# A change to a kernel

A Trainium2 kernel in raw Bass. Each change is traced through the code before it is run; then its result is given, and at the end why.

## The inputs

The reference program's inputs, by name, type and shape:

~~~text
L0_attn_a_x: float32 [16, 256, 128]
L0_attn_a_w_qkv: float32 [384, 128]
L0_attn_a_b_qkv: float32 [384]
L0_attn_a_w_out: float32 [128, 128]
L0_attn_a_b_out: float32 [128]
L0_attn_a_omega: float32 [2, 16, 8, 32]
L0_attn_a_quad_nodes: float32 [2]
L0_attn_a_quad_weights: float32 [2]
L0_attn_b_ln_g: float32 [128]
L0_attn_b_ln_b: float32 [128]
L0_attn_b_in_proj_w: float32 [512, 128]
L0_attn_b_conv_w: float32 [256, 1, 4]
L0_attn_b_conv_b: float32 [256]
L0_attn_b_x_proj_w: float32 [40, 256]
L0_attn_b_dt_proj_w: float32 [256, 8]
L0_attn_b_dt_proj_b: float32 [256]
L0_attn_b_A_log: float32 [256, 16]
L0_attn_b_D: float32 [256]
L0_attn_b_out_proj_w: float32 [128, 256]
L0_attn_b_glu_w: float32 [256, 128]
L0_attn_b_glu_b: float32 [256]
L0_ffn_w_gate: float32 [352, 128]
L0_ffn_w_up: float32 [352, 128]
L0_ffn_w_down: float32 [128, 352]
~~~

## The kernel

This version passes the check below. Parts that the changes do not touch are left out, as marked.

~~~python
from contextlib import ExitStack
from copy import copy
import concourse.bass as bass
from concourse import mybir
ALU = mybir.AluOpType
ACT = mybir.ActivationFunctionType
AXIS = mybir.AxisListType
F32 = mybir.dt.float32
BF16 = mybir.dt.bfloat16
U32 = mybir.dt.uint32
P = 128
C = 128
BATCH, SEQ = 16, 256
SEQS = 2
TILES = SEQS * SEQ // P
TOK = SEQS * SEQ
GROUPS = BATCH // SEQS
HEADS, HD = 16, 8
NODES, FEAT = 2, 32
PAIRS = HEADS // 2
PH = NODES * FEAT
HALF = HEADS // 2
CE = HD + 1
CR = HALF * CE
CHUNKS = SEQ // P
HID = 352
FP4_BLOCK = 16
HCH = [(0, 128), (128, 128), (256, 96)]
INNER, STATES, TAPS, RANK = 256, 16, 4, 8
DT = INNER // P
SLOTS = SEQS * PAIRS
PARTS = 3
BC = 2 * STATES
LN_EPS = 1e-5
EXP_LOW, EXP_HIGH = 2.0611536224385579e-09, 4.8516519540979028e+08
EXPONENT = 0x7F800000
ROUND = 1.5 * 2.0 ** 22
STATE_BUFFERS = 3
S_BUFFERS = 3
QKV_BANKS = [2, 3, 1, 0]
assert SLOTS == STATES
class Group:
    def __init__(self, register, offset):
        self.register, self.offset = register, offset
    def times(self, factor, plus):
        constant = self.offset * factor + plus
        return constant if self.register is None else self.register * factor + constant
class Turn:
    def __init__(self, register, i):
        offset = 0 if register is not None else i
        self.new, self.mid, self.old = [Group(register, offset - k) for k in range(3)]
        self.is_first = i == 0
        self.is_draining = i == GROUPS
        self.is_last = i == GROUPS + 1
        self.has_new = i < GROUPS
        self.has_mid = 1 <= i <= GROUPS
        self.has_old = i >= 2
class Events:
    def __init__(self, sem, per_group, unit):
        self.sem, self.per_group, self.unit = sem, per_group, unit
    def at(self, group, n):
        return group.times(self.per_group * self.unit, (2 * self.per_group + n) * self.unit)
def build(nc, x_in, w_qkv_t, b_qkv, w_out_t, b_out, omega_t, nodes, weights, ln_g, ln_b, in_wx_t,
# ... lines 64 to 66 left out
    def sb(name, shape, dtype=F32):
        return ctx.enter_context(nc.sbuf_tensor(name, shape, dtype))
    def sem(name):
        return ctx.enter_context(nc.semaphore(name))
    every_event = []
    def events(name, per_group, unit=1):
        e = Events(sem(name), per_group, unit)
        every_event.append(e)
        return e
    with ctx:
        bank = ctx.enter_context(nc.psum_tensor("bank", [P, 8, 512], F32))
# ... lines 78 to 170 left out
        scaled = sem("weights_scaled")
        class Norm:
            def __init__(self, name):
                self.stats = sb(name + "_stats", [P, TILES, 6])
                self.mean_var = sb(name + "_mv", [P, TILES, 2])
                self.rstd = sb(name + "_rstd", [P, TILES])
                self.counted = events(name + "_counted", 1)
                self.var = events(name + "_var", 1)
                self.eps = events(name + "_eps", 1)
                self.dev = events(name + "_rstd_ready", 1)
                self.normed = events(name + "_normed", TILES)
        class Quant:
            def __init__(self, name, n, rounded, magic):
                self.n, self.blocks = n, n // FP4_BLOCK
                self.scale = sb(name + "_scale", [P, self.blocks])
                self.inv = sb(name + "_inv", [P, self.blocks])
                self.rounded = rounded[:, 0:n]
                self.magic = magic[:, 0:n]
        class Ffn:
            def __init__(self, name, first_bank, result):
                self.bank = first_bank
                self.out = result
                self.reused = True
                self.norm = Norm(name + "_ln")
                self.xq = sb(name + "_xq", [P, TILES * C])
                self.xqt = sb(name + "_xqt", [P, TOK])
                rounded = sb(name + "_rounded", [P, 2 * HID])
                magic = sb(name + "_magic", [P, 2 * HID])
                self.quant_x = Quant(name + "_qx", TILES * C, rounded, magic)
                self.tanh = self.h = self.hq = sb(name + "_h", [P, 2, HID])
                self.ht = sb(name + "_ht", [P, 2, 3, P])
                self.quant_h = Quant(name + "_qh", 2 * HID, rounded, magic)
                self.steps = events(name + "_vector_steps", 7 + 2 * 7)
                self.x_rounded = events(name + "_x_rounded", 1)
                self.xq_done = events(name + "_xq", 1)
                self.xt_ps = events(name + "_xt_in_psum", 1)
                self.xt = events(name + "_xt", 1)
                self.gates_ps = events(name + "_gates_in_psum", 2)
                self.gu_ps = events(name + "_gate_up_in_psum", 2)
                self.tanh_done = events(name + "_tanh", 2)
                self.gu_used = events(name + "_gate_up_used", 2)
                self.h_lifted = events(name + "_h_plus_magic", 2)
                self.h_rounded = events(name + "_h_rounded", 2)
                self.hq_done = events(name + "_hq", 2)
                self.ht_ps = events(name + "_ht_in_psum", 2)
                self.ht_done = events(name + "_ht", 2)
                self.down_ps = events(name + "_down_in_psum", 2)
                self.result = events(name + "_result", 2)
        norm_a = Norm("a_ln")
        norm_o = Norm("b_outer_ln")
        norm_i = Norm("b_inner_ln")
        ffn_a = Ffn("a_ffn", 0, bank[:, 2:4, HID:HID + C])
        ffn_b = Ffn("b_ffn", 4, bank[:, 6, 0:2 * C].rearrange("p (t c) -> p t c", c=C))
        ffn_b_aside = copy(ffn_b)
        ffn_b_aside.bank, ffn_b_aside.out = ffn_a.bank, ffn_a.out
        ffn_b_last = copy(ffn_b_aside)
        ffn_b_last.tanh = ffn_b_last.h = ffn_b_last.hq = ffn_a.h
        ffn_b_last.ht, ffn_b_last.quant_h, ffn_b_last.reused = ffn_a.ht, ffn_a.quant_h, False
        late = Group(None, GROUPS - 2)
        x_loaded = events("x_loaded", 1, 16)
        stored = events("stored", 1, 16)
        residual = events("a_residual_plus_bias", 1)
        xnt_ps = events("a_xnt_in_psum", 1)
        xnt = events("a_xnt", 1)
        qkv_ps = events("a_qkv_in_psum", TILES)
        qk_done = events("a_qk_biased", TILES)
        v_done = events("a_v_biased", TILES)
        squared = events("a_squared", 1)
        sumsq = events("a_sum_of_squares", 1)
        sumsq_max = events("a_sum_guarded", 1)
        norm_log = events("a_log_of_sum", 1)
        rnorm_rough = events("a_rnorm_before_newton", 1)
        newton = events("a_newton_steps", 3)
        rnorm_done = events("a_rnorm", 1)
        zn_done = events("a_zn", SEQS)
        znt_ps = events("a_znt_in_psum", SEQS)
        znt_done = events("a_znt", SEQS)
        proj_ps = events("a_proj_in_psum", SLOTS)
        exp_done = events("a_exp", SLOTS)
        sq_done = events("a_proj_squared", SLOTS)
        clipped = events("a_exp_clipped", SLOTS)
        feat_done = events("a_features", SLOTS)
        s_ps = events("a_scores_in_psum", SLOTS)
        s_diag_done = events("a_scores_masked", SLOTS)
        s_cross_done = events("a_scores_cross", SLOTS)
        ctx_ps = events("a_context_in_psum", SLOTS)
        ctx_t_done = events("a_context_t", SEQS)
        ctx_tok_ps = events("a_context_by_token_in_psum", SEQS)
        den_steps = events("a_denominator_steps", 2 * SEQS)
        att_done = events("a_attention", SEQS)
        att_t_ps = events("a_attention_t_in_psum", 1)
        att_t_done = events("a_attention_t", 1)
        proj_out_ps = events("a_out_proj_in_psum", 1)
        x1_done = events("a_x1", 1)
        xskip_done = events("b_x_plus_skip", 1)
        xnt_b_ps = events("b_xnt_in_psum", 1)
        xnt_b_done = events("b_xnt", 1)
        xp_ps = events("b_x_in_psum", DT)
        tapped_done = events("b_x_times_taps", DT)
        conv_steps = events("b_conv_sums", DT * (TAPS - 1))
        half_x_done = events("b_half_x", DT)
        tanh_x_done = events("b_tanh_x", DT)
        u_done = events("b_u", DT)
        z_ps = events("b_z_in_psum", DT)
# ... lines 275 to 309 left out
        def tiles_of(dram, group):
            start = group.times(TILES, 0)
            rows = dram[start:start + TILES] if group.register is None else dram[bass.ds(start, TILES)]
            return rows.rearrange("j p c -> p j c")
        def turns(engine, body):
            body(Turn(None, 0))
            body(Turn(None, 1))
            with engine.Fori(2, GROUPS) as i:
                body(Turn(i, 2))
            body(Turn(None, GROUPS))
            body(Turn(None, GROUPS + 1))
        carried = sem("waits_carried")
        def carry_wait(engine):
            engine.sem_inc(carried, 1)
        block = ctx.enter_context(nc.Block())
        @block.sync
        def _(sp):
# ... lines 327 to 333 left out
            for e in every_event:
                if e is not x_loaded:
                    sp.sem_inc(e.sem, 2 * e.per_group * e.unit)
            sp.dma_start(wnat[:, 0:2 * P].rearrange("p (k c) -> p k c", k=2),
# ... lines 338 to 345 left out
            def load_x(group):
                sp.wait_ge(norm_a.normed.sem, norm_a.normed.at(group, 0))
                carry_wait(sp)
                sp.wait_ge(residual.sem, residual.at(group, 0))
                carry_wait(sp)
                sp.dma_start(xa[:], tiles_of(x_tiles, group)).then_inc(x_loaded.sem, 16)
            def load(dst, src):
                sp.dma_start(dst, src).then_inc(loaded, 16)
# ... lines 354 to 369 left out
            def store_out(group):
                sp.wait_ge(ffn_b.result.sem, ffn_b.result.at(group, 2))
                carry_wait(sp)
                sp.dma_start(tiles_of(out_tiles, group), x4[:]).then_inc(stored.sem, 16)
# ... lines 374 to 382 left out
        def _(pool):
# ... lines 384 to 429 left out
            def scale_hidden(f, group, pair):
                q = f.quant_h
                pool.wait_ge(f.h_lifted.sem, f.h_lifted.at(group, pair + 1))
                pool.tensor_tensor(q.rounded, q.rounded, q.magic, ALU.subtract).then_inc(
                    f.h_rounded.sem, 1)
                pool.wait_ge(f.h_rounded.sem, f.h_rounded.at(group, pair + 1))
                pool.wait_ge(f.ht_ps.sem, f.ht_ps.at(group, pair))
                pool.tensor_tensor(
                    blocks(f.hq[:].rearrange("p t n -> p (t n)")),
                    blocks(q.rounded), across(q.scale[:], q.blocks), ALU.mult).then_inc(
                        f.hq_done.sem, 1)
            def read_out(group, s):
                pool.wait_ge(state_done.sem, state_done.at(group, s + 1))
# ... lines 443 to 448 left out
            def attention_rest(turn, k):
                new, mid = turn.new, turn.mid
                if turn.has_new and k == 0:
                    deviation(norm_a, new)
                if turn.has_mid and k == 2:
                    deviation(ffn_a.norm, mid)
                if turn.has_new and k == 3:
                    if turn.is_first:
                        pool.wait_ge(loaded, 16 * LOADS)
                    pool.wait_ge(x_loaded.sem, x_loaded.at(new, 1))
                    pool.wait_ge(x1_done.sem, x1_done.at(mid, 1))
                    pool.tensor_tensor(
                        xab[:], xa[:], bout[:].unsqueeze(1).broadcast_to([P, TILES, C]), ALU.add
                    ).then_inc(residual.sem, 1)
                if turn.has_mid and k in (8, 12):
                    scale_hidden(ffn_a, mid, (k - 8) // 4)
                if turn.is_last and k in (2, 6):
                    scale_hidden(ffn_b_aside, late, (k - 2) // 4)
                if turn.has_new and k == 9:
                    pool.wait_ge(rnorm_rough.sem, rnorm_rough.at(new, 1))
                    pool.tensor_tensor(newton_t[:], rnorm[:], rnorm[:], ALU.mult).then_inc(
                        newton.sem, 1)
                    pool.wait_ge(newton.sem, newton.at(new, 1))
                    pool.tensor_tensor(newton_t[:], newton_t[:], sumsq_qk[:], ALU.mult).then_inc(
                        newton.sem, 1)
                    pool.wait_ge(newton.sem, newton.at(new, 2))
                    carry_wait(pool)
                    pool.tensor_scalar(newton_t[:], newton_t[:], -0.5, 1.5, ALU.mult, ALU.add
                                       ).then_inc(newton.sem, 1)
                    pool.wait_ge(newton.sem, newton.at(new, 3))
                    pool.tensor_tensor(rnorm[:], rnorm[:], newton_t[:], ALU.mult).then_inc(
                        rnorm_done.sem, 1)
                if turn.has_mid and k == 15:
                    deviation(norm_o, mid)
# ... lines 483 to 547 left out
            def body(turn):
# ... lines 549 to 554 left out
                if turn.is_last:
                    scale_hidden(ffn_b, turn.old, 0)
                    scale_hidden(ffn_b_last, turn.old, 1)
            turns(pool, body)
        @block.scalar
        def _(act):
            def features_in(ga, s):
                act.wait_ge(proj_ps.sem, proj_ps.at(ga, s + 1))
                act.wait_ge(feat_done.sem, feat_done.at(ga, s - 1))
                act.activation(expf[:, s % 2], bank[:, 0], ACT.Exp,
                                           bias=minus_s[:], scale=root2s[:]).then_inc(
                                               exp_done.sem, 1)
                act.activation(sqf[:, s % 2], bank[:, 0], ACT.Square).then_inc(sq_done.sem, 1)
# ... lines 568 to 577 left out
            def c_out(gb, s):
                act.wait_ge(bc_ps.sem, bc_ps.at(gb, s + 1))
                act.wait_ge(read_done.sem, read_done.at(gb, max(s + 1 - STATE_BUFFERS, 0)))
                act.activation(c_row[:, s % STATE_BUFFERS], bank[:, 5], ACT.Copy).then_inc(c_row_done.sem, 1)
            def cross(ga, s):
                act.wait_ge(s_diag_done.sem, s_diag_done.at(ga, s + 1))
                act.wait_ge(ctx_ps.sem, ctx_ps.at(ga, max(s + 1 - S_BUFFERS, 0)))
                act.activation(s_sb[:, s % S_BUFFERS, :, P:SEQ], bank[:, 1:3, P:SEQ], ACT.Copy).then_inc(
                    s_cross_done.sem, 1)
            def context_t(group, b):
                act.wait_ge(ctx_ps.sem, ctx_ps.at(group, PAIRS * (b + 1)))
                act.wait_ge(ctx_tok_ps.sem, ctx_tok_ps.at(group, b))
                act.activation(ctx_t[:], bank[0:CR, 3], ACT.Copy).then_inc(ctx_t_done.sem, 1)
            def ffn_tanh(f, group, pair):
                act.wait_ge(f.gates_ps.sem, f.gates_ps.at(group, pair + 1))
                if f.reused:
                    act.wait_ge(f.gu_used.sem, f.gu_used.at(group, pair))
                act.activation(f.tanh[:], bank[:, f.bank:f.bank + 2, 0:HID], ACT.Tanh, scale=0.5
                               ).then_inc(f.tanh_done.sem, 1)
            def ffn_ht(f, group, pair):
                act.wait_ge(f.ht_ps.sem, f.ht_ps.at(group, pair + 1))
                act.activation(
                    f.ht[:, :, 0:2], bank[:, f.bank:f.bank + 2, 0:2 * P].rearrange(
                        "p b (k t) -> p b k t", t=P), ACT.Copy)
                act.activation(f.ht[0:96, :, 2], bank[0:96, f.bank:f.bank + 2, 2 * P:3 * P],
                               ACT.Copy).then_inc(f.ht_done.sem, 1)
            def attention_rest(turn, k):
                new, mid = turn.new, turn.mid
                if turn.has_mid and k == 0:
                    act.wait_ge(att_t_ps.sem, att_t_ps.at(mid, 1))
                    act.activation(att_t[:], bank[:, 0], ACT.Copy).then_inc(att_t_done.sem, 1)
                if turn.has_new and k == 2:
                    act.wait_ge(xnt_ps.sem, xnt_ps.at(new, 1))
                    act.activation(xnt_a[:], bank[:, 0], ACT.Copy).then_inc(xnt.sem, 1)
                if turn.has_new and k == 4:
                    for t in range(TILES):
                        act.wait_ge(qkv_ps.sem, qkv_ps.at(new, t + 1))
                        act.activation(qk[:, t], bank[:, QKV_BANKS[t], 0:2 * C], ACT.Copy
                                       ).then_inc(qk_done.sem, 1)
                        act.activation(
                            vext[:, t].rearrange("p g (h e) -> p g h e", e=CR + CE)[:, :, :, 0:HD],
                            bank[:, QKV_BANKS[t], 2 * C:3 * C].rearrange(
                                "p (g h d) -> p g h d", g=2, d=HD), ACT.Copy).then_inc(
                                    v_done.sem, 1)
                if turn.has_new and k == 5:
                    act.wait_ge(qk_done.sem, qk_done.at(new, TILES))
                    act.activation(qk_sq[:].rearrange("p k t -> p (k t)"),
                                   qk[:].rearrange("p t c -> p (t c)"), ACT.Square).then_inc(squared.sem, 1)
                if turn.has_mid and k == 5:
                    act.wait_ge(ffn_a.xt_ps.sem, ffn_a.xt_ps.at(mid, 1))
                    act.activation(ffn_a.xqt[:], bank[:, 0], ACT.Copy).then_inc(ffn_a.xt.sem, 1)
                if turn.has_mid and k in (6, 11):
                    ffn_tanh(ffn_a, mid, (k - 6) // 5)
                if turn.is_last and k in (0, 5):
                    ffn_tanh(ffn_b_aside, late, k // 5)
                if turn.is_last and k in (3, 7):
                    ffn_ht(ffn_b_aside, late, (k - 3) // 4)
                if turn.has_new and k == 7:
                    act.wait_ge(sumsq_max.sem, sumsq_max.at(new, 1))
                    act.activation(rnorm[:], sumsq_qk[:], ACT.Ln).then_inc(norm_log.sem, 1)
                    act.wait_ge(norm_log.sem, norm_log.at(new, 1))
                    act.activation(rnorm[:], rnorm[:], ACT.Exp, scale=-0.5).then_inc(
                        rnorm_rough.sem, 1)
                if turn.has_new and k == 12:
                    for b in range(SEQS):
                        act.wait_ge(znt_ps.sem, znt_ps.at(new, b + 1))
                        act.activation(
                            znt[:, b], bank[:, 3].rearrange("p (k t) -> p k t", k=2), ACT.Copy
                        ).then_inc(znt_done.sem, 1)
                if turn.has_mid and k in (9, 13):
                    ffn_ht(ffn_a, mid, (k - 9) // 4)
            def mixer_rest(turn, k):
                mid, old = turn.mid, turn.old
                if turn.is_first and k == 1:
                    act.wait_ge(loaded, 16 * LOADS)
                    act.activation(neg_a[:], neg_a[:], ACT.Exp).then_inc(exp_a, 1)
                if turn.is_first and k == DERIVED:
                    act.wait_ge(turned, 1)
                    act.activation(wgate[:], bank[:, 4, 0:HID], ACT.Copy).then_inc(copied, 1)
                    act.activation(wup[:], bank[:, 5, 0:HID], ACT.Copy).then_inc(copied, 1)
                    act.activation(wdown[:, 0:2], bank[:, 6, 0:2 * P].rearrange("p (k c) -> p k c", c=P),
                                   ACT.Copy, scale=0.5).then_inc(copied, 1)
                    act.activation(wdown[0:96, 2], bank[0:96, 6, 2 * P:3 * P], ACT.Copy, scale=0.5
                                   ).then_inc(copied, 1)
                if turn.has_old and k == 1:
                    act.wait_ge(mix_ps.sem, mix_ps.at(old, 1))
                    act.activation(mix_t[:], bank[:, 6], ACT.Gelu).then_inc(gelu_done.sem, 1)
                if turn.has_mid and k == 2:
                    act.wait_ge(xnt_b_ps.sem, xnt_b_ps.at(mid, 1))
                    act.activation(
                        xnt_b[:], bank[:, 4], ACT.Identity, scale=lng[:], bias=lnb[:]).then_inc(xnt_b_done.sem, 1)
                if turn.has_old and k == 2:
                    act.wait_ge(glu_ps.sem, glu_ps.at(old, 1))
                    act.activation(gate_t, bank[:, 7], ACT.Tanh, scale=0.5, bias=bglu[:, 1:2]
                                   ).then_inc(gate_tanh_done.sem, 1)
                if turn.has_mid and k in (3, 4):
                    c = k - 3
                    act.wait_ge(xp_ps.sem, xp_ps.at(mid, c + 1))
                    act.wait_ge(y_ps.sem, y_ps.at(turn.old, STATES))
                    for t in range(TAPS):
                        last = act.activation(tapped[t][:, c], bank[:, 4 + c], ACT.Identity,
                                              scale=convw[:, c, t:t + 1])
                    last.then_inc(tapped_done.sem, 1)
                if turn.has_mid and k in (5, 6):
                    c = k - 5
                    act.wait_ge(conv_steps.sem, conv_steps.at(mid, (TAPS - 1) * (c + 1)))
                    act.activation(half_x[:, c], tapped[TAPS - 1][:, c], ACT.Identity, scale=0.5,
                                   bias=convb[:, c:c + 1]).then_inc(half_x_done.sem, 1)
                    act.activation(tanh_x[:, c], tapped[TAPS - 1][:, c], ACT.Tanh, scale=0.5,
                                   bias=convb[:, c:c + 1]).then_inc(tanh_x_done.sem, 1)
                if turn.has_mid and k == 5:
                    for c in range(DT):
                        act.wait_ge(z_ps.sem, z_ps.at(mid, c + 1))
                        act.activation(tanh_z[:, c], bank[:, 4 + c], ACT.Tanh, scale=0.5
                                       ).then_inc(tanh_z_done.sem, 1)
                if turn.has_mid and k == 9:
                    act.wait_ge(xdbl_ps.sem, xdbl_ps.at(mid, 1))
# ... lines 695 to 703 left out
                if turn.has_old and not turn.is_draining and not turn.is_last and k in (7, 12):
                    ffn_tanh(ffn_b, old, (k - 7) // 5)
                if turn.has_mid and k == 12:
                    act.wait_ge(dt_abs_done.sem, dt_abs_done.at(mid, DT))
# ... lines 708 to 712 left out
                if turn.has_old and k == 6:
                    act.wait_ge(ffn_b.xt_ps.sem, ffn_b.xt_ps.at(old, 1))
                    act.activation(ffn_b.xqt[:], bank[:, 6], ACT.Copy).then_inc(ffn_b.xt.sem, 1)
            def body(turn):
                if turn.has_mid:
# ... lines 718 to 725 left out
                for k in range(SLOTS):
                    if turn.has_new and k + 1 < SLOTS:
                        features_in(turn.new, k + 1)
                    if (turn.has_old and not turn.is_draining and not turn.is_last
                            and k in (11, 15)):
                        ffn_ht(ffn_b, turn.old, (k - 11) // 4)
                    if turn.has_new:
                        if k == PAIRS + 1:
# ... lines 734 to 739 left out
                if turn.is_last:
                    for pair, f in enumerate((ffn_b, ffn_b_last)):
                        ffn_tanh(f, turn.old, pair)
                    for pair, f in enumerate((ffn_b, ffn_b_last)):
                        ffn_ht(f, turn.old, pair)
            turns(act, body)
        @block.vector
        def _(dve):
# ... lines 748 to 790 left out
            def normalise(norm, group, src, dst):
                dve.wait_ge(norm.dev.sem, norm.dev.at(group, 1))
                for t in range(TILES):
                    dve.tensor_scalar(
                        dst[:, t], src[:, t], norm.mean_var[:, t, 0:1], norm.rstd[:, t:t + 1],
                        ALU.subtract, ALU.mult).then_inc(norm.normed.sem, 1)
            def round_start(f, group, q, values, guard, n):
                step = f.steps
                dve.tensor_reduce(q.scale[:], blocks(values), AXIS.X, ALU.max,
                                  apply_absolute_value=True).then_inc(step.sem, 1)
# ... lines 801 to 808 left out
            def round_end(f, group, q, values, n):
                step = f.steps
                dve.wait_ge(step.sem, step.at(group, n + 4))
                dve.tensor_scalar(q.magic.bitcast(U32), values.bitcast(U32), EXPONENT, None,
# ... lines 813 to 818 left out
            def ffn_normalise(f, group, src):
                normalise(f.norm, group, src, f.xq[:].rearrange("p (t c) -> p t c", c=C))
            def ffn_input_start(f, group):
                dve.wait_ge(f.norm.normed.sem, f.norm.normed.at(group, TILES))
                round_start(f, group, f.quant_x, f.xq[:], 1e-12, 0)
            def ffn_input_end(f, group):
                q = f.quant_x
                round_end(f, group, q, f.xq[:], 0).then_inc(f.steps.sem, 1)
                dve.wait_ge(f.steps.sem, f.steps.at(group, 7))
                dve.tensor_tensor(q.rounded, q.rounded, q.magic, ALU.subtract).then_inc(
                    f.x_rounded.sem, 1)
# ... lines 830 to 833 left out
            def hidden_start(f, group, pair):
                dve.wait_ge(f.tanh_done.sem, f.tanh_done.at(group, pair + 1))
                dve.scalar_tensor_tensor(
                    f.h[:], f.tanh[:], 1.0, bank[:, f.bank:f.bank + 2, 0:HID], ALU.add,
                    ALU.mult).then_inc(f.steps.sem, 1)
                dve.wait_ge(f.steps.sem, f.steps.at(group, 7 + 7 * pair + 1))
                dve.wait_ge(f.gu_ps.sem, f.gu_ps.at(group, pair + 1))
                dve.tensor_tensor(f.h[:], f.h[:], bank[:, f.bank + 2:f.bank + 4, 0:HID], ALU.mult
                                  ).then_inc(f.gu_used.sem, 1)
                dve.wait_ge(f.gu_used.sem, f.gu_used.at(group, pair + 1))
                if f.reused:
                    dve.wait_ge(f.hq_done.sem, f.hq_done.at(group, pair))
                round_start(f, group, f.quant_h, f.h[:].rearrange("p t n -> p (t n)"), 2e-12,
                            8 + 7 * pair)
            def hidden_end(f, group, pair):
                round_end(f, group, f.quant_h, f.h[:].rearrange("p t n -> p (t n)"), 8 + 7 * pair
                          ).then_inc(f.h_lifted.sem, 1)
            def ffn_result(f, group, pair, x_src, dst):
                dve.wait_ge(f.down_ps.sem, f.down_ps.at(group, pair + 1))
                tiles = slice(2 * pair, 2 * pair + 2)
                dve.tensor_tensor(
                    dst[:, tiles], f.out, x_src[:, tiles], ALU.add).then_inc(f.result.sem, 1)
            def features(ga, s):
                dve.wait_ge(exp_done.sem, exp_done.at(ga, s + 1))
# ... lines 858 to 865 left out
            def drive(gb, s):
                dve.wait_ge(bc_ps.sem, bc_ps.at(gb, s + 1))
                dve.wait_ge(read_done.sem, read_done.at(gb, max(s + 1 - STATE_BUFFERS, 0)))
                dve.tensor_tensor(
                    state[:, s % STATE_BUFFERS], dtu[:], bank[:, 4].unsqueeze(1).broadcast_to([P, DT, TOK]),
                    ALU.mult).then_inc(drive_done.sem, 1)
# ... lines 872 to 899 left out
            def attention_rest(turn, k):
                new, mid = turn.new, turn.mid
                if turn.has_new and k == 0:
                    dve.wait_ge(x_loaded.sem, x_loaded.at(new, 1))
                    statistics(norm_a, new, xa)
                if turn.has_new and k == 1:
                    dve.wait_ge(att_t_ps.sem, att_t_ps.at(mid, 1))
                    normalise(norm_a, new, xa, xn_a)
                if turn.has_mid and k == 2:
                    dve.wait_ge(proj_out_ps.sem, proj_out_ps.at(mid, 1))
                    dve.wait_ge(residual.sem, residual.at(mid, 1))
                    dve.wait_ge(xskip_done.sem, xskip_done.at(mid, 0))
                    dve.tensor_tensor(x1[:], bank[:, 1].rearrange("p (t c) -> p t c", c=C),
                                      xab[:], ALU.add).then_inc(x1_done.sem, 1)
                    dve.wait_ge(x1_done.sem, x1_done.at(mid, 1))
                    statistics(ffn_a.norm, mid, x1)
                if turn.has_mid and k == 3:
                    ffn_normalise(ffn_a, mid, x1)
                    ffn_input_start(ffn_a, mid)
                if turn.has_mid and k == 4:
                    ffn_input_end(ffn_a, mid)
                if turn.has_new and k == 6:
                    dve.wait_ge(squared.sem, squared.at(new, 1))
                    dve.tensor_reduce(
                        sumsq_qk[:], qk_sq[:].rearrange("p k (h d) -> p (k h) d", d=HD), AXIS.X,
                        ALU.add).then_inc(sumsq.sem, 1)
                    dve.wait_ge(sumsq.sem, sumsq.at(new, 1))
                    dve.tensor_scalar(sumsq_qk[:], sumsq_qk[:], 1e-24, None, ALU.max).then_inc(
                        sumsq_max.sem, 1)
                if turn.has_mid and k in (7, 11):
                    hidden_start(ffn_a, mid, (k - 7) // 4)
                if turn.has_mid and k in (8, 12):
                    hidden_end(ffn_a, mid, (k - 8) // 4)
                if turn.has_new and k == 10:
                    dve.wait_ge(rnorm_done.sem, rnorm_done.at(new, 1))
                    for b in range(SEQS):
                        rows = slice(CHUNKS * b, CHUNKS * (b + 1))
                        cols = slice(CHUNKS * 2 * HEADS * b, CHUNKS * 2 * HEADS * (b + 1))
                        v = qk[:, rows].rearrange("p t (h d) -> p (t h) d", d=HD)
                        dve.tensor_tensor(
                            v, v, rnorm[:, cols].unsqueeze(2).broadcast_to(
                                [P, CHUNKS * 2 * HEADS, HD]), ALU.mult).then_inc(zn_done.sem, 1)
                if turn.is_last and k in (1, 5):
                    hidden_start(ffn_b_aside, late, (k - 1) // 4)
                if turn.is_last and k in (2, 6):
                    hidden_end(ffn_b_aside, late, (k - 2) // 4)
                if turn.is_last and k in (5, 8):
                    ffn_result(ffn_b_aside, late, (k - 5) // 3, x3, x4)
                if turn.has_mid and k in (11, 14):
                    ffn_result(ffn_a, mid, (k - 11) // 3, x1, x2)
                if turn.has_mid and k == 15:
                    dve.wait_ge(ffn_a.result.sem, ffn_a.result.at(mid, 2))
                    statistics(norm_o, mid, x2)
            def mixer_rest_early(turn, k):
# ... lines 954 to 969 left out
            def mixer_rest(turn, k):
                mid, old = turn.mid, turn.old
                if turn.is_first and k < DERIVED:
                    round_weights(k)
                if turn.is_first and k == DERIVED:
                    dve.wait_ge(loaded, 16 * LOADS)
                    dve.tensor_scalar(convb[:], convb[:], 0.5, None, ALU.mult).then_inc(scaled, 1)
                    dve.tensor_scalar(wmix[:], wmix[:], 0.5, None, ALU.mult).then_inc(scaled, 1)
                    dve.tensor_scalar(bglu[:, 1:2], bglu[:, 1:2], 0.5, None, ALU.mult).then_inc(scaled, 1)
                    dve.wait_ge(exp_a, 1)
                    dve.tensor_scalar(neg_a[:], neg_a[:], -1.0, None, ALU.mult).then_inc(scaled, 1)
                if turn.has_old and k == 0:
                    dve.wait_ge(y_ps.sem, y_ps.at(old, STATES))
                    for c in range(DT):
                        dve.scalar_tensor_tensor(
                            y[:, c], u[:, c], dskip[:, c:c + 1], bank[:, 6 + c], ALU.mult, ALU.add
                        ).then_inc(y_skip_done.sem, 1)
                if turn.has_mid and k == 0:
                    normalise(norm_o, mid, x2, skip)
                    dve.wait_ge(norm_o.normed.sem, norm_o.normed.at(mid, TILES))
                    statistics(norm_i, mid, skip)
                if turn.has_mid and k == 1:
                    normalise(norm_i, mid, skip, xn_b)
                if turn.has_mid and k == 6:
                    for c in range(DT):
                        dve.wait_ge(tanh_z_done.sem, tanh_z_done.at(mid, c + 1))
                        dve.scalar_tensor_tensor(silu_z[:, c], tanh_z[:, c], 1.0, bank[:, 4 + c],
                                                 ALU.add, ALU.mult).then_inc(silu_z_done.sem, 1)
                    for c in range(DT):
                        dve.wait_ge(half_x_done.sem, half_x_done.at(mid, c + 1))
                        dve.wait_ge(tanh_x_done.sem, tanh_x_done.at(mid, c + 1))
                        dve.scalar_tensor_tensor(u[:, c], tanh_x[:, c], 1.0, half_x[:, c],
                                                 ALU.add, ALU.mult).then_inc(u_done.sem, 1)
                if turn.has_old and k == 4:
                    ffn_normalise(ffn_b, old, x3)
                    ffn_input_start(ffn_b, old)
                if turn.has_old and k == 5:
                    ffn_input_end(ffn_b, old)
                if turn.is_draining or turn.is_last:
                    return
                if turn.has_old and k in (8, 12):
                    hidden_start(ffn_b, old, (k - 8) // 4)
                if turn.has_old and k in (9, 13):
                    hidden_end(ffn_b, old, (k - 9) // 4)
                if turn.has_old and k in (11, 15):
                    ffn_result(ffn_b, old, (k - 11) // 4, x3, x4)
            def body(turn):
# ... lines 1017 to 1039 left out
                if turn.is_last:
                    for pair, f in enumerate((ffn_b, ffn_b_last)):
                        hidden_start(f, turn.old, pair)
                        hidden_end(f, turn.old, pair)
                    for pair, f in enumerate((ffn_b, ffn_b_last)):
                        ffn_result(f, turn.old, pair, x3, x4)
            turns(dve, body)
        @block.tensor
        def _(pe):
            pe.wait_ge(built, BUILT)
            pe.wait_ge(attention_loaded, 16 * ATTENTION_LOADS)
            def transpose_tiles(dst, src):
                for t in range(TILES):
                    last = pe.transpose(dst[:, t * P:(t + 1) * P], src[:, t], ident[:])
                return last
            def project(ga, s):
                b, j = divmod(s, PAIRS)
                pe.wait_ge(znt_done.sem, znt_done.at(ga, b + 1))
                pe.wait_ge(sq_done.sem, sq_done.at(ga, s))
                pe.matmul(bank[:, 0], omega[:, j], znt[:, b], start=True, stop=True).then_inc(
                    proj_ps.sem, 1)
# ... lines 1061 to 1072 left out
            def context(ga, s, heads):
# ... lines 1074 to 1078 left out
                for h in heads:
# ... lines 1080 to 1082 left out
                    pe.matmul(o, vext[:, CHUNKS * b, half, columns], s_sb[:, s % S_BUFFERS, h, 0:SEQ],
                              start=(head == 0), stop=False)
                    last = pe.matmul(o[:, P:], vext[:, CHUNKS * b + 1, half, columns],
                                     s_sb[:, s % S_BUFFERS, h, SEQ:], start=False,
                                     stop=(head == HALF - 1))
                if 1 in heads:
# ... lines 1089 to 1098 left out
            def spread_bc(gb, s):
                pe.wait_ge(drive_done.sem, drive_done.at(gb, s))
                pe.wait_ge(c_row_done.sem, c_row_done.at(gb, s))
                pe.matmul(bank[:, 4], spread[:, s], bc_parts[:], start=True, stop=True)
                pe.matmul(bank[:, 5], spread[:, STATES + s], bc_parts[:], start=True,
                                   stop=True).then_inc(bc_ps.sem, 1)
            def sum_states(gb, s):
                if s == 0:
                    if gb.register is None and gb.offset == GROUPS - 1:
                        pe.wait_ge(ffn_b.xt.sem, ffn_b.xt.at(gb, 0))
                    else:
                        pe.wait_ge(ffn_b.result.sem, ffn_b.result.at(gb, 0))
                    pe.wait_ge(dt_pos_done.sem, dt_pos_done.at(gb, DT))
                pe.wait_ge(read_done.sem, read_done.at(gb, s + 1))
                for k in range(DT):
                    last = pe.matmul(bank[:, 6 + k], ident[:], read[:, s % STATE_BUFFERS, k],
                                     start=(s == 0), stop=(s == STATES - 1))
                last.then_inc(y_ps.sem, 1)
            def gates(f, group, pair):
                for t in range(2):
                    tile = f.xqt[:, (2 * pair + t) * P:(2 * pair + t + 1) * P]
                    last = pe.matmul(bank[:, f.bank + t, 0:HID], tile, wgate[:], start=True,
                                     stop=True)
                last.then_inc(f.gates_ps.sem, 1)
            def ups(f, group, pair):
                if f.reused:
                    pe.wait_ge(f.gu_used.sem, f.gu_used.at(group, pair))
                for t in range(2):
                    tile = f.xqt[:, (2 * pair + t) * P:(2 * pair + t + 1) * P]
                    last = pe.matmul(bank[:, f.bank + 2 + t, 0:HID], tile, wup[:], start=True,
                                     stop=True)
                last.then_inc(f.gu_ps.sem, 1)
            def hidden_t(f, group, pair):
                pe.wait_ge(f.hq_done.sem, f.hq_done.at(group, pair + 1))
                for t in range(2):
                    for k, (c0, size) in enumerate(HCH):
                        last = pe.transpose(bank[0:size, f.bank + t, k * P:(k + 1) * P],
                                            f.hq[:, t, c0:c0 + size], ident[:])
                last.then_inc(f.ht_ps.sem, 1)
            def down(f, group, pair):
                pe.wait_ge(f.ht_done.sem, f.ht_done.at(group, pair + 1))
                if f.reused:
                    pe.wait_ge(f.result.sem, f.result.at(group, pair))
                for t in range(2):
                    for k, (c0, size) in enumerate(HCH):
                        last = pe.matmul(f.out[:, t],
                                         f.ht[0:size, t, k], wdown[0:size, k],
                                         start=(k == 0), stop=(k == 2))
                last.then_inc(f.down_ps.sem, 1)
            def attention_rest(turn, k):
                new, mid = turn.new, turn.mid
                if turn.has_mid and k == 0:
                    pe.wait_ge(att_done.sem, att_done.at(mid, SEQS))
                    transpose_tiles(bank[:, 0], att).then_inc(att_t_ps.sem, 1)
                if turn.has_mid and k == 1:
                    pe.wait_ge(att_t_done.sem, att_t_done.at(mid, 1))
                    for t in range(TILES):
                        last = pe.matmul(bank[:, 1, t * C:(t + 1) * C], att_t[:, t * P:(t + 1) * P],
                                         wout[:], start=True, stop=True)
                    last.then_inc(proj_out_ps.sem, 1)
                if turn.has_new and k == 2:
                    pe.wait_ge(norm_a.normed.sem, norm_a.normed.at(new, TILES))
                    transpose_tiles(bank[:, 0], xn_a).then_inc(xnt_ps.sem, 1)
                if turn.has_new and k == 3:
                    pe.wait_ge(xnt.sem, xnt.at(new, 1))
                    for t in range(TILES):
                        if QKV_BANKS[t] == 1:
                            pe.wait_ge(x1_done.sem, x1_done.at(mid, 1))
                        pe.matmul(bank[:, QKV_BANKS[t], 0:3 * C], ones[:], bqkv[:], start=True,
                                  stop=False)
                        pe.matmul(bank[:, QKV_BANKS[t], 0:3 * C], xnt_a[:, t * P:(t + 1) * P],
                                  wqkv[:], start=False, stop=True).then_inc(qkv_ps.sem, 1)
                if turn.has_new and k == 5:
                    pe.wait_ge(v_done.sem, v_done.at(new, TILES))
                if turn.has_mid and k == 5:
                    pe.wait_ge(ffn_a.xq_done.sem, ffn_a.xq_done.at(mid, 1))
                    transpose_tiles(bank[:, 0], ffn_a.xq[:].rearrange(
                        "p (t c) -> p t c", c=C)).then_inc(ffn_a.xt_ps.sem, 1)
                if turn.has_mid and k == 6:
                    pe.wait_ge(ffn_a.xt.sem, ffn_a.xt.at(mid, 1))
                    gates(ffn_a, mid, 0)
                    ups(ffn_a, mid, 0)
                if turn.is_last and k == 0:
                    gates(ffn_b_aside, late, 0)
                    ups(ffn_b_aside, late, 0)
                if turn.is_last and k in (3, 7):
                    hidden_t(ffn_b_aside, late, (k - 3) // 4)
                if turn.is_last and k in (4, 8):
                    down(ffn_b_aside, late, (k - 4) // 4)
                if turn.is_last and k == 4:
                    gates(ffn_b_aside, late, 1)
                if turn.is_last and k == 3:
                    ups(ffn_b_aside, late, 1)
                if turn.has_mid and k in (9, 13):
                    hidden_t(ffn_a, mid, (k - 9) // 4)
                if turn.has_mid and k in (10, 14):
                    down(ffn_a, mid, (k - 10) // 4)
                if turn.has_mid and k == 10:
                    gates(ffn_a, mid, 1)
                if turn.has_mid and k == 9:
                    ups(ffn_a, mid, 1)
                if turn.has_new and k == 12:
                    pe.wait_ge(ffn_a.gu_used.sem, ffn_a.gu_used.at(mid, 2))
                    pe.wait_ge(ffn_a.result.sem, ffn_a.result.at(mid, 1))
                    for b in range(SEQS):
                        pe.wait_ge(zn_done.sem, zn_done.at(new, b + 1))
                        pe.wait_ge(znt_done.sem, znt_done.at(new, b))
                        for part in range(2):
                            for t in range(CHUNKS):
                                last = pe.transpose(
                                    bank[:, 3, (CHUNKS * part + t) * P:(CHUNKS * part + t + 1) * P],
                                    qk[:, CHUNKS * b + t, part * C:(part + 1) * C], ident[:])
                        last.then_inc(znt_ps.sem, 1)
            def mixer_rest(turn, k):
                mid, old = turn.mid, turn.old
                if turn.is_first and k == DERIVED:
                    pe.wait_ge(derived, DERIVED)
                    for w in range(2):
                        for h, (c0, size) in enumerate(HCH):
                            pe.transpose(bank[:, 4 + w, c0:c0 + size],
                                         wnat[0:size, (3 * w + h) * P:(3 * w + h + 1) * P],
                                         ident[0:size, 0:size])
                    for h, (c0, size) in enumerate(HCH):
                        last = pe.transpose(bank[0:size, 6, h * P:(h + 1) * P],
                                            wnat[:, 6 * P + c0:6 * P + c0 + size], ident[:])
                    last.then_inc(turned, 1)
                if turn.is_first and k == DERIVED + 1:
                    pe.wait_ge(scaled, 4)
                    pe.wait_ge(copied, 4)
                if turn.has_old and k == 1:
                    pe.wait_ge(y_skip_done.sem, y_skip_done.at(old, 1))
                    for c in range(DT):
                        pe.wait_ge(y_done.sem, y_done.at(old, c + 1))
                        last = pe.matmul(bank[:, 6], wmix[:, c], y[:, c], start=(c == 0),
                                         stop=(c == DT - 1))
                    last.then_inc(mix_ps.sem, 1)
                if turn.has_mid and k == 2:
                    pe.wait_ge(norm_i.normed.sem, norm_i.normed.at(mid, TILES))
                    transpose_tiles(bank[:, 4], xn_b).then_inc(xnt_b_ps.sem, 1)
                if turn.has_old and k == 2:
                    pe.wait_ge(gelu_done.sem, gelu_done.at(old, 1))
# ... lines 1240 to 1253 left out
                        pe.wait_ge(tapped_done.sem, tapped_done.at(mid, c + 1))
                        pe.matmul(bank[:, 4 + c], wz[:, c * P:(c + 1) * P], xnt_b[:], start=True,
                                  stop=True).then_inc(z_ps.sem, 1)
                if turn.has_mid and k == 9:
                    pe.wait_ge(u_done.sem, u_done.at(mid, DT))
                    if not turn.is_draining:
                        pe.wait_ge(ffn_b.gu_used.sem, ffn_b.gu_used.at(old, 1))
                    for c in range(DT):
                        last = pe.matmul(bank[0:PARTS * BC + RANK, 7], wx[:, c], u[:, c],
                                         start=(c == 0), stop=(c == DT - 1))
                    last.then_inc(xdbl_ps.sem, 1)
                if turn.has_mid and k in (10, 11):
                    c = k - 10
                    pe.wait_ge(xdbl_done.sem, xdbl_done.at(mid, 1))
                    pe.wait_ge(dt_pos_done.sem, dt_pos_done.at(mid, c))
                    pe.matmul(bank[:, 7], wdt[96:96 + RANK, c * P:(c + 1) * P],
                              xdbl[96:96 + RANK], start=True, stop=True).then_inc(dt_ps.sem, 1)
                if turn.has_old and k == 6:
                    pe.wait_ge(ffn_b.xq_done.sem, ffn_b.xq_done.at(old, 1))
                    transpose_tiles(bank[:, 6], ffn_b.xq[:].rearrange(
                        "p (t c) -> p t c", c=C)).then_inc(ffn_b.xt_ps.sem, 1)
                if turn.is_draining or turn.is_last:
                    return
                if turn.has_old and k == 7:
                    pe.wait_ge(ffn_b.xt.sem, ffn_b.xt.at(old, 1))
                    if turn.has_mid:
                        pe.wait_ge(silu_z_done.sem, silu_z_done.at(mid, DT))
                    gates(ffn_b, old, 0)
                    ups(ffn_b, old, 0)
                if turn.has_old and k in (11, 15):
                    down(ffn_b, old, (k - 11) // 4)
                if turn.has_old and k == 11:
                    gates(ffn_b, old, 1)
                if turn.has_old and k == 12:
                    if turn.has_mid:
                        pe.wait_ge(dt_pos_done.sem, dt_pos_done.at(mid, DT))
                    pe.wait_ge(ffn_b.result.sem, ffn_b.result.at(old, 1))
                    ups(ffn_b, old, 1)
            def body(turn):
                new, mid, old = turn.new, turn.mid, turn.old
                if turn.has_mid:
                    context_by_token(turn.mid, 1)
                for k in range(SLOTS):
                    if turn.has_old:
                        if k + 1 < SLOTS:
                            spread_bc(old, k + 1)
                        if k > 1:
                            sum_states(old, k - 2)
                    attention_rest(turn, k)
                if turn.has_new:
                    project(new, 0)
                if turn.has_old:
                    sum_states(old, STATES - 2)
                    sum_states(old, STATES - 1)
                if turn.has_new:
                    pe.wait_ge(ffn_a.result.sem, ffn_a.result.at(new, 0))
                for k in range(SLOTS):
                    if turn.has_new:
                        if k + 1 < SLOTS:
                            project(new, k + 1)
                        if k > 1:
                            context(new, k - 2, [0])
                        scores(new, k, [0])
                    if (turn.has_old and not turn.is_draining and not turn.is_last
                            and k in (11, 15)):
                        hidden_t(ffn_b, old, (k - 11) // 4)
                    if turn.has_new:
                        if k > 1:
                            context(new, k - 2, [1])
                        scores(new, k, [1])
                        if k == PAIRS + 1:
                            context_by_token(new, 0)
                    mixer_rest(turn, k)
                if turn.has_mid:
                    pe.wait_ge(spread_built, 1)
                    pe.wait_ge(parts_done.sem, parts_done.at(mid, 1))
                    if turn.is_draining:
                        pe.wait_ge(silu_z_done.sem, silu_z_done.at(mid, DT))
                    else:
                        pe.wait_ge(ffn_b.ht_done.sem, ffn_b.ht_done.at(old, 2))
                    spread_bc(mid, 0)
                if turn.has_new:
                    context(new, SLOTS - 2, [0, 1])
                    context(new, SLOTS - 1, [0, 1])
                if turn.is_last:
                    pe.wait_ge(ffn_b.xt.sem, ffn_b.xt.at(old, 1))
                    for pair, f in enumerate((ffn_b, ffn_b_last)):
                        gates(f, old, pair)
                        ups(f, old, pair)
                    for pair, f in enumerate((ffn_b, ffn_b_last)):
                        hidden_t(f, old, pair)
                        down(f, old, pair)
            turns(pe, body)
def blocks(values):
    return values.rearrange("p (b e) -> p b e", e=FP4_BLOCK)
def across(scales, n):
    return scales.unsqueeze(2).broadcast_to([P, n, FP4_BLOCK])
ATTENTION_LOADS = 5
LOADS = 16
BUILT = 9 + 2 + 3 + 3 + 2 + 1
DERIVED = 9
def kernel(**inputs):
    import numpy as np
    import concourse.bacc as bacc
    from concourse.bass_utils import run_bass_kernel_spmd
    nc = bacc.Bacc("TRN2", target_bir_lowering=False, num_devices=1)
    a = {k: np.asarray(v) for k, v in inputs.items()}
    A, B, F = "L0_attn_a_", "L0_attn_b_", "L0_ffn_"
    def head_pairs(omega):
        t = omega.transpose(1, 2, 0, 3).reshape(HEADS, HD, PH)
        laid = np.zeros((HEADS, HD, PAIRS, 2, PH), omega.dtype)
        for h in range(HEADS):
            laid[h, :, h // 2, h % 2] = t[h]
        return laid.reshape(HEADS * HD, PAIRS, 2 * PH)
    def columns(v):
        return v.reshape(-1, P).T
    layout = {
# ... lines 1371 to 1376 left out
        "nodes": np.tile(np.repeat(a[A + "quad_nodes"], FEAT), 2)[:, None],
        "weights": np.tile(np.repeat(a[A + "quad_weights"], FEAT), 2)[:, None],
# ... lines 1379 to 1397 left out
    for name, value in layout.items():
        value = np.ascontiguousarray(value)
        arrays[name + "_dram"] = value
        args.append(nc.dram_tensor(name + "_dram", value.shape, mybir.dt.from_np(value.dtype),
                                   kind="ExternalInput").ap())
    args.append(nc.dram_tensor("out_dram", (BATCH, SEQ, C), F32, kind="ExternalOutput").ap())
# ... lines 1404 to 1406 left out
~~~

## The check

Each version is built for the chip and then run in the instruction-level simulator with its race detector on. The run must end, and the outputs must be finite and agree with the reference within bounds. A version can fail by a data race, a semaphore race, a deadlock, NaN or inf, wrong values, a read of memory that it has not written, or a refusal by the build. The simulator fills memory that was never written with NaN and refuses most reads of bytes that still belong to an earlier tile. The race detector takes semaphore waits and drains, with what follows from them, as order. Queue order serves between TensorE's matmuls and transposes, except in the row-tile case below; on another engine it does not order a compute instruction's write after an earlier compute instruction's read, whatever the distance. It also counts as data races, when nothing orders them, two engines on one PSUM bank and 32-partition quadrant, reads included; two matmuls from different row tiles of one tiling mode into one bank and quadrant; and two Pool instructions in which different Q7 cores both read or both write the same 16 partitions, the cores being counted from each operand's start partition. A wait on an engine's compute instruction covers its earlier compute instructions. Most reads of SBUF or PSUM bytes last written under another tensor's name are refused, padding included.

## Change 1, to the kernel above

~~~diff
--- before.py
+++ after.py
@@ -1,5 +1,4 @@
 from contextlib import ExitStack
-from copy import copy
 import concourse.bass as bass
 from concourse import mybir
 ALU = mybir.AluOpType
@@ -221,11 +220,20 @@
         norm_i = Norm("b_inner_ln")
         ffn_a = Ffn("a_ffn", 0, bank[:, 2:4, HID:HID + C])
         ffn_b = Ffn("b_ffn", 4, bank[:, 6, 0:2 * C].rearrange("p (t c) -> p t c", c=C))
-        ffn_b_aside = copy(ffn_b)
-        ffn_b_aside.bank, ffn_b_aside.out = ffn_a.bank, ffn_a.out
-        ffn_b_last = copy(ffn_b_aside)
-        ffn_b_last.tanh = ffn_b_last.h = ffn_b_last.hq = ffn_a.h
-        ffn_b_last.ht, ffn_b_last.quant_h, ffn_b_last.reused = ffn_a.ht, ffn_a.quant_h, False
+        class FfnElsewhere:
+            def __init__(self, f, banks_of, buffers_of):
+                self.bank, self.out = banks_of.bank, banks_of.out
+                self.reused = buffers_of is f
+                self.xqt = f.xqt
+                self.tanh, self.h, self.hq = buffers_of.tanh, buffers_of.h, buffers_of.hq
+                self.ht, self.quant_h = buffers_of.ht, buffers_of.quant_h
+                self.steps = f.steps
+                self.gates_ps, self.gu_ps, self.tanh_done = f.gates_ps, f.gu_ps, f.tanh_done
+                self.gu_used, self.h_lifted, self.h_rounded = f.gu_used, f.h_lifted, f.h_rounded
+                self.hq_done, self.ht_ps, self.ht_done = f.hq_done, f.ht_ps, f.ht_done
+                self.down_ps, self.result = f.down_ps, f.result
+        ffn_b_aside = FfnElsewhere(ffn_b, ffn_a, ffn_b)
+        ffn_b_last = FfnElsewhere(ffn_b, ffn_a, ffn_a)
         late = Group(None, GROUPS - 2)
         x_loaded = events("x_loaded", 1, 16)
         stored = events("stored", 1, 16)
@@ -644,8 +652,8 @@
                         act.activation(
                             znt[:, b], bank[:, 3].rearrange("p (k t) -> p k t", k=2), ACT.Copy
                         ).then_inc(znt_done.sem, 1)
-                if turn.has_mid and k in (9, 13):
-                    ffn_ht(ffn_a, mid, (k - 9) // 4)
+                if turn.has_mid and k in (10, 14):
+                    ffn_ht(ffn_a, mid, (k - 10) // 4)
             def mixer_rest(turn, k):
                 mid, old = turn.mid, turn.old
                 if turn.is_first and k == 1:
@@ -1189,8 +1197,6 @@
                     gates(ffn_b_aside, late, 1)
                 if turn.is_last and k == 3:
                     ups(ffn_b_aside, late, 1)
-                if turn.has_mid and k in (9, 13):
-                    hidden_t(ffn_a, mid, (k - 9) // 4)
                 if turn.has_mid and k in (10, 14):
                     down(ffn_a, mid, (k - 10) // 4)
                 if turn.has_mid and k == 10:
@@ -1297,6 +1303,9 @@
                     if turn.has_old:
                         if k + 1 < SLOTS:
                             spread_bc(old, k + 1)
+                    if turn.has_mid and k in (10, 14):
+                        hidden_t(ffn_a, mid, (k - 10) // 4)
+                    if turn.has_old:
                         if k > 1:
                             sum_states(old, k - 2)
                     attention_rest(turn, k)
~~~

### Trace

1. The diff, hunk by hunk.
 - Import: `from copy import copy` goes.
 - Ffn objects: `ffn_b_aside` and `ffn_b_last` become `FfnElsewhere` objects, with banks 0 to 3, `out`, buffers, flags and event references.
 - Scalar: `ffn_ht(ffn_a, ...)` moves from k in (9, 13) to (10, 14). It reads banks 0, 1, writes `ht` and increments `ht_done`.
 - Tensor `attention_rest`: `hidden_t(ffn_a, ...)` leaves k in (9, 13).
 - Tensor `body`: `hidden_t` now runs at k in (10, 14), between `spread_bc(old, k + 1)` and `sum_states(old, k - 2)`. It reads `hq`, writes banks 0, 1 and increments `ht_ps`.

2. Values in the new class. Before, `ffn_b_aside` had bank 0, `out = bank[:, 2:4, 352:480]`, ffn_b's buffers and `reused` True. `FfnElsewhere(ffn_b, ffn_a, ffn_b)` gives those, since `buffers_of is f` holds. Before, `ffn_b_last` had bank 0, ffn_a's out, `h`, `ht` and `quant_h`, and `reused` False. `FfnElsewhere(ffn_b, ffn_a, ffn_a)` gives the same. No `events(...)` call is made, so `every_event` is unchanged.

3. Is an attribute missing?
 - `gates` and `ups` use xqt, bank, gates_ps, gu_ps, gu_used, reused.
 - `ffn_tanh` adds tanh and tanh_done.
 - `hidden_start` adds h, steps, hq_done, quant_h. `hidden_end` adds h_lifted.
 - `scale_hidden` adds h_rounded, ht_ps, hq.
 - `ffn_ht` and `down` add ht, ht_done, out, result, down_ps.
 
 All are set. `norm`, `xq`, `quant_x`, `x_rounded`, `xq_done`, `xt_ps` and `xt` are absent, but the printed callers of those pass `ffn_b` itself. Parts of `round_start` and `round_end` are left out; their printed lines use `f.steps`. No other printed use of `copy` remains.

4. Tensor order in a middle turn.
 - Before: k=9: spread_bc(10), sum_states(7), hidden_t(0), ups(1); k=10: spread_bc(11), sum_states(8), down(0), gates(1).
 - After: k=9: spread_bc(10), sum_states(7), ups(1); k=10: spread_bc(11), hidden_t(0), sum_states(8), down(0), gates(1).
 - Second pair: k=14: spread_bc(15), hidden_t(1), sum_states(12), down(1).
 
 Does every `down` still follow its transpose? `down(0)` waits `ht_done.at(mid, 1)`, which Scalar raises after `ht_ps.at(mid, 1)`. Both stand earlier in the queues at k=10.

5. Deadlock question: hidden_t(0) now sits behind spread_bc(11), which waits `c_row_done.at(gb, 11)`, so c_out(10) must run. If Scalar issued c_out(10) after `attention_rest(10)`, its `ffn_ht` would wait on hidden_t(0) in a cycle. The lines of Scalar's `body` that hold the call are left out. Printed waits of the passing version fix the order. At k=2, Scalar waits `xnt_ps`, raised by Tensor in `attention_rest(2)`, which stands behind spread_bc(3). That needs c_row_done 3, so c_out(2). The passing version would hang in turns with both new and old unless c_out(2) came before Scalar's `attention_rest(2)`. The call stands in a k loop, so c_out(10) comes before `ffn_ht` at k=10, and c_out(14) before the one at k=14. This cycle does not form.

6. Same question through Vector: spread_bc(11) waits drive_done 11, so drive(10). In Vector's `attention_rest`, the first wait that depends on hidden_t(0) is at k=11: `hidden_start` needs tanh_done 2, from gates(1), issued after down(0). In the passing version gates(1) also followed spread_bc(11), so drive(10) must already have come before Vector's rest(11). For pair 1, `ffn_result` at k=14 waits down_ps 2, and down(1) followed spread_bc(15) before too, so drive(14) precedes it. Nothing new closes there.

7. Through Pool: drive(10) and c_out(10) wait read_done 8. In Pool's `attention_rest`, the first wait depending on hidden_t(0) is scale_hidden(1) at k=12, with h_lifted 2 and ht_ps 1. h_lifted 2 already depended on gates(1), so on spread_bc(11) and sum_states(8). Hence read_out(7) and read_out(8) precede it. `read_out` and `scan` are partly left out; this argument needs only that their order passed.

8. Scalar now runs its k=10 `decay_in` and `c_out` before ffn_ht(0). `decay_in` is left out. Could it wait on something behind ht_done? ht_done 1 releases down(0), gates(1) and the later Tensor work. Scalar's own tanh(1) at k=11 is behind `decay_in` in both versions, and Vector's rest(11) waits for that tanh. Anything that `decay_in` needs therefore cannot lie behind that rest. Tensor's later issues remain: sum_states(8) stands behind hidden_t(0), which needs only hq_done 1, from Pool at k=8. It does not need ffn_ht. Closed.

9. Banks 0 and 1. hidden_t(0) overwrites the gates that `hidden_start(0)` read. It waits hq_done 1, reached through h_lifted after `gu_used`, so Vector is finished. gates(1) follows down(0), whose wait on ht_done 1 covers both Scalar reads. hidden_t(1) waits hq_done 2, after Vector read gates(1). For the next `project` into bank 0, down(1)'s wait on ht_done 2 is already past on Tensor, so there is no collision with ffn_ht(1).

10. Banks 2 and 3. ups(1) at k=9 lost the hq_done wait that stood before it. Its own line is `pe.wait_ge(f.gu_used.sem, f.gu_used.at(group, pair))`, value 1 for the group, raised by the Vector instruction that reads banks 2 and 3. The reads of the qkv results there finished before `v_done` at k=5. At k=12, Tensor waits gu_used 2 and result 1, then writes bank 3. Scalar copies that into `znt` at k=12. down(1) writes columns 352:480 of bank 3 at k=14 behind ht_done 2, which follows the znt copies in Scalar's queue and covers them. Moving `ffn_ht` later keeps that order.

11. Buffers. `tanh`, `h` and `hq` are one buffer. Scalar's tanh(1) at k=11 overwrites what hidden_t(0) reads; it waits gates_ps 2, on a Tensor instruction issued after hidden_t(0). The Trainium skill states that matmuls start and complete in program order, so that increment covers the transposes. ffn_ht(1) overwrites `ht` after ht_ps 2, issued after down(0). Pool's hq(1) write waits ht_ps 1. All three are ordered.

12. Edge turns. Turn 0 has no mid, so nothing is issued. Turn 1 has no old: hidden_t runs bare, and Scalar's matching `ffn_ht` has the same guard. Turn GROUPS has mid and old, as in the middle. Turn GROUPS + 1 has no mid; its `ffn_b_aside` calls at k 3 and 7 are unmoved. Two hidden_t and two ffn_ht calls are issued per group on both sides, so the per-group counts hold.

13. Weighing. The riskiest point is hidden_t(0) queued behind spread_bc(11) with Scalar's `ffn_ht` waiting for it. It closes because c_out(10) must precede that copy, as the `xnt_ps` wait at k=2 shows, and because `ffn_ht` moved with the transpose. Left-out lines of `body`, `decay_in` and `round_start` keep a small doubt. The forecast is a pass.

Verdict before the run: it passes the check (chance of passing: 92 in 100).

### Result

The version passed the check.

## Why change 1 passed

A near version deadlocked:

~~~text
DeadlockException: Deadlock detected!
simulate(): machine quiescent with 7 timeline(s) still parked — deadlock:
  Core 0: ACT waits for PE, PE waits for ACT.
  The program has branches, so an instruction said to be still to come may never run.
  Core 0: ACT is stuck at I-1060 (EventSemaphore, just before kernel.py:595): a_ffn_gates_in_psum (Sem136) is 5 and must be >= 6. PE I-4072 (Matmult, kernel.py:1120) would add 1, but comes 8 instructions after I-4064, where PE is stuck; 4 more instructions would add to it.
[cut]
~~~

From that version to this one:

~~~diff
--- before.py
+++ after.py
@@ -1,4 +1,3 @@
 from contextlib import ExitStack
-from copy import copy
 import concourse.bass as bass
 from concourse import mybir
@@ -222,9 +221,18 @@
         ffn_a = Ffn("a_ffn", 0, bank[:, 2:4, HID:HID + C])
         ffn_b = Ffn("b_ffn", 4, bank[:, 6, 0:2 * C].rearrange("p (t c) -> p t c", c=C))
-        ffn_b_aside = copy(ffn_b)
-        ffn_b_aside.bank, ffn_b_aside.out = ffn_a.bank, ffn_a.out
-        ffn_b_last = copy(ffn_b_aside)
-        ffn_b_last.tanh = ffn_b_last.h = ffn_b_last.hq = ffn_a.h
-        ffn_b_last.ht, ffn_b_last.quant_h, ffn_b_last.reused = ffn_a.ht, ffn_a.quant_h, False
+        class FfnElsewhere:
+            def __init__(self, f, banks_of, buffers_of):
+                self.bank, self.out = banks_of.bank, banks_of.out
+                self.reused = buffers_of is f
+                self.xqt = f.xqt
+                self.tanh, self.h, self.hq = buffers_of.tanh, buffers_of.h, buffers_of.hq
+                self.ht, self.quant_h = buffers_of.ht, buffers_of.quant_h
+                self.steps = f.steps
+                self.gates_ps, self.gu_ps, self.tanh_done = f.gates_ps, f.gu_ps, f.tanh_done
+                self.gu_used, self.h_lifted, self.h_rounded = f.gu_used, f.h_lifted, f.h_rounded
+                self.hq_done, self.ht_ps, self.ht_done = f.hq_done, f.ht_ps, f.ht_done
+                self.down_ps, self.result = f.down_ps, f.result
+        ffn_b_aside = FfnElsewhere(ffn_b, ffn_a, ffn_b)
+        ffn_b_last = FfnElsewhere(ffn_b, ffn_a, ffn_a)
         late = Group(None, GROUPS - 2)
         x_loaded = events("x_loaded", 1, 16)
@@ -627,6 +635,6 @@
                     act.wait_ge(ffn_a.xt_ps.sem, ffn_a.xt_ps.at(mid, 1))
                     act.activation(ffn_a.xqt[:], bank[:, 0], ACT.Copy).then_inc(ffn_a.xt.sem, 1)
-                if turn.has_mid and k in (6, 10):
-                    ffn_tanh(ffn_a, mid, (k - 6) // 4)
+                if turn.has_mid and k in (6, 11):
+                    ffn_tanh(ffn_a, mid, (k - 6) // 5)
                 if turn.is_last and k in (0, 5):
                     ffn_tanh(ffn_b_aside, late, k // 5)
~~~

The place most open to breakage is Scalar's queue around the moved copy. `ffn_ht(ffn_a, mid, (k - 10) // 4)` makes the first copy at k=10. The next tanh of this FFN stays at `if turn.has_mid and k in (6, 11):`, so pair 1's tanh comes after it. Tensor at k=10 issues `hidden_t` pair 0, then `down` pair 0, which waits `f.ht_done`, then `gates` pair 1. Scalar copies, `down` proceeds, `gates` raises `gates_ps`, and tanh runs at k=11.

The near version has the tanh at `k in (6, 10)`. In `attention_rest` that line stands above the `ffn_ht` line, so at k=10 the tanh is queued first. It waits for `gates` pair 1, which stands behind `down` pair 0, which waits for the copy queued behind the tanh.

The message fits group 0: `a_ffn_gates_in_psum` starts at 2 * 2 = 4, pair 0 makes it 5, and pair 1's tanh needs 6. PE waits for ACT at I-4064, likely the `ht_done` wait in `down`.

The deciding rule comes from the code: an engine's later instruction cannot release a wait that holds an earlier one in the same queue. The Trainium skill gives ScalarE a strict FIFO queue.

On a chip. No chip run of this version is shown, and a pass in the simulator leaves that open.

The trace in hindsight. The forecast was right. Step 4 came nearest the deciding point: it set `hidden_t`, `down` and `gates` pair 1 in order at k=10 and noted that the `ht_ps` producer stands ahead of `down`. No step asked whether Scalar's copy at k=10 precedes the tanh at k=11 that waits for `gates` pair 1, which is the order that the near version breaks. Step 11 used that tanh only for overwriting. Steps 5 to 8 argued about left-out lines of `body`, `decay_in`, `read_out` and `scan` from the printed waits of the passing version; the pass settles those doubts in the simulator.

To carry over. When a copy that releases one matmul group moves to a later k, compare its new place with the other instructions of the same Scalar queue, above all one that waits for a matmul queued behind that group.
